# A change to a kernel

A Trainium2 kernel in raw Bass. Each change is traced through the code before it is run; then its result is given, and at the end why.

## The inputs

The reference program's inputs, by name, type and shape:

~~~text
L0_attn_u: float32 [8, 512, 128]
L0_attn_dt: float32 [64]
L0_attn_A: float32 [64]
L0_attn_Bmat: float32 [128, 64]
L0_attn_C: float32 [64, 128]
L0_attn_D: float32 [128]
L0_attn_norm_w: float32 [128]
L0_ffn_w_red: float32 [128, 16]
L0_ffn_wg: float32 [8, 16]
L0_ffn_W1: float32 [8, 128, 256]
L0_ffn_b1: float32 [8, 256]
L0_ffn_W2: float32 [8, 256, 128]
L0_ffn_b2: float32 [8, 128]
L0_c: float32 [8, 128]
L0_wmod: float32 [128, 768]
L1_attn_Wq: float32 [1024, 128]
L1_attn_Wk: float32 [1024, 128]
L1_attn_Wv: float32 [1024, 128]
L1_attn_Wlr: float32 [32, 128]
L1_attn_Wbeta: float32 [32, 128]
L1_attn_Wo: float32 [128, 1024]
L1_attn_W_in_init: float32 [1, 64, 16, 64]
L1_attn_W_out_init: float32 [1, 64, 16, 64]
L1_ffn_Wg: float32 [128, 8]
L1_ffn_W1: float32 [8, 128, 512]
L1_ffn_b1: float32 [8, 512]
L1_ffn_W2: float32 [8, 512, 128]
L1_ffn_b2: float32 [8, 128]
L1_c: float32 [8, 128]
L1_wmod: float32 [128, 768]
~~~

## The kernel

This version passes the check below. Parts that the changes do not touch are left out, as marked.

~~~python
from contextlib import ExitStack
import concourse.bass as bass
from concourse import mybir
ALU = mybir.AluOpType
ACT = mybir.ActivationFunctionType
AX_X = mybir.AxisListType.X
F32 = mybir.dt.float32
BF16 = mybir.dt.bfloat16
I32 = mybir.dt.int32
ds = bass.ds
P = 128
B, L, C = 8, 512, 128
BP = B // 2
CH = 64
NC = L // CH
T = BP * NC
W8 = NC * C
S = 64
E = 8
F0 = 256
F1 = 512
CAP = 256
H, D = 16, 64
HP = H // 2
HD = H * D
TILES0 = T + E
GRP = 4
ACT_TILES = 5
FRONT_NORMS = ((0, 0), (0, 1), (0, 2), (0, 3), (1, 0), (1, 1), (1, 2), (1, 3))
LN_EPS, RMS_EPS = 1e-5, 1e-6
BASE_LR, BASE_WD = 0.001, 0.9
SA, CA, GA, SB, CB, GB = range(6)
class Chain:
    def __init__(self, eng, sem):
        self.eng, self.sem, self.base, self.k = eng, sem, 0, 0
    def link(self, ins):
        ins.then_inc(self.sem, 1)
        self.k += 1
        self.eng.wait_ge(self.sem, self.base + self.k)
    def enter(self, i, per):
        self.outer, self.per = self.base + self.k, per
        self.base, self.k = self.outer + i * per, 0
    def step(self):
        assert self.k == self.per, (self.k, self.per)
        self.base, self.k = self.outer, 0
    def leave(self, n):
        if self.k:
            self.step()
        self.base = self.outer + n * self.per
def program(nc, A):
    ctx = ExitStack()
    with ctx:
        def sb(name, shape, dt=F32):
            return ctx.enter_context(nc.sbuf_tensor(name, shape, dt))
        def sem(name):
            return ctx.enter_context(nc.semaphore(name))
        x_sb = sb("x_sb", [P, T * C])
        mod = [sb(f"mod{l}", [P, BP * 6 * C]) for l in range(2)]
        ident = sb("ident", [P, P])
        ones_f = sb("ones_f", [P, P])
        hT = sb("hT", [P, (T + 1) * P])
        w_qkv = sb("w_qkv", [P, 3 * HD])
        w_o = sb("w_o", [P, HP * C])
        small = sb("small", [P, 512])
        masks = sb("masks", [P, 4 * P], BF16)
        before, before_own, all_ones, own_ones = (masks[:, n * P:(n + 1) * P] for n in range(4))
        iota_b = sb("iota_b", [P, CAP], BF16)
        consts = sb("consts", [P, 128])
        iota_t, first_w, edges, tile_no = (consts[:, a:b] for a, b in ((0, 40), (40, 48), (56, 88), (88, 120)))
        part_no, batch_bit = consts[:, 120:121], consts[:, 121:122]
        arena = sb("arena", [P, 31744])
        def view(at, n, dt=F32):
            v = arena[:, at:at + n]
            return v if dt is F32 else v.bitcast(dt)
        sums, var, rstd = small[:, 0:T], small[:, 32:32 + T], small[:, 64:64 + T]
        ln_eps, rms_eps = small[:, 96:97], small[:, 97:98]
        dt2, a2, dts, decay = (small[:, 98 + n:99 + n] for n in range(4))
        dt_terms = small[:, 102:106]
        mod_cols = [small[:, 448 + 32 * l:480 + 32 * l] for l in range(2)]
        psum = ctx.enter_context(nc.psum_tensor("psum", [P, 4096], F32))
        ps = [psum[:, 1024 * i:1024 * (i + 1)] for i in (0, 2, 1, 3)]
        xc = view(0, T * C)
        xn = [[view(2048 * k + 1024 * u, W8) for u in range(2)] for k in range(2)]
        h_rows = [view(4096 + 1024 * u, W8) for u in range(2)]
        sq = view(6144, W8)
        rms, ups = ([view(7168 + 1024 * k + L * u, L) for u in range(2)] for k in range(2))
        stats = view(9216, 6 * T)
        xs = [view(9472 + 1024 * u, W8) for u in range(2)]
        a_bc = view(11520, L)
        spread = view(12032, 3 * T)
        states = [view(19712 + L * u, L) for u in range(2)]
        nb, bmat, normw = view(20736, S), view(20800, S), view(20864, 1)
        cmat, d_bc = view(20880, C), view(23024, C)
        c_gated, d_gated = ([view(21008 + 512 * k + C * bp, C) for bp in range(BP)] for k in range(2))
        gate_sign, gate_size = (view(22032 + 496 * n, 496) for n in range(2))
        ct, cth = view(23408, 16), view(23424, 16)
        st = [view(28672 + 512 * l, 512) for l in range(2)]
        wm = [view(29696 + 768 * l, 768) for l in range(2)]
        w1a, w2a, b1a, b2a = view(12288, E * F0), view(14336, E * F0), view(16384, E * F0), view(18432, E * C)
        logits, shifted, e_exp, pick, onehot, cum, rank = (view(19456 + 256 * n, T * E) for n in range(7))
        onehot_b = view(21504, T * E // 2, BF16)
        n_cmp = view(21632, 320)
        tile_hot = view(21952, T * 40)
# ... lines 104 to 139 left out
        h_dram = [nc.dram_tensor(f"h_rows{f}", (B * L, C), F32, kind="Internal").ap() for f in range(2)]
        o_dram = nc.dram_tensor("o_rows", (TILES0 * P, C), F32, kind="Internal").ap()
        y_dram = nc.dram_tensor("y_rows", (P + 2 * B * L, C), F32, kind="Internal").ap()
        group_stats, group_mv, group_rstd, group_bias = (small[:, a:b] for a, b in ((0, 24), (24, 32), (32, 36), (36, 40)))
        qk = [view(2048 * u, 2048) for u in range(2)]
        th = [view(4096 + 1024 * u, 1024) for u in range(2)]
# ... lines 146 to 157 left out
        w_out = [view(24576 + 2048 * bp, 1024) for bp in range(BP)]
        y_gated = small[:, 128:256]
        z_max = small[:, 256:288]
        z_sum, z_rec = ([small[:, 288 + 64 * k + 32 * u:320 + 64 * k + 32 * u] for u in range(2)] for k in range(2))
        s_sum = small[:, 416:432]
        phase_end, passed = sem("phase_end"), sem("passed")
        x_in = [sem(f"x_in{bp}") for bp in range(BP)]
# ... lines 165 to 172 left out
        ln_scaled, h_ready = sem("ln_scaled"), sem("h_ready")
        a0_exp, a0_par, a0_sq, a0_up, a0_rms, a0_rec, a0_scaled, a0_scan, a0_spread, a0_y, a0_gates, a0_shifted, a0_added = (
            sem("a0_" + n) for n in ("exp", "par", "sq", "up", "rms", "rec", "scaled", "scan", "spread", "y", "gates", "shifted", "added"))
        a1_w, wlb_in = sem("a1_w"), sem("wlb_in")
# ... lines 177 to 205 left out
        def tiles(ap, i, n=NC):
            return ap[:, ds(i * (n * C), n * C)].rearrange("p (t c) -> p t c", c=C)
        def mod_of(l, bp, j):
            return mod[l][:, ds(bp * (6 * C) + j * C, C)]
        def over_tiles(ap, n=NC):
            return ap.unsqueeze(1).to_broadcast([P, n, C])
        def finish(eng, n):
            eng.drain().then_inc(phase_end, 1)
            eng.wait_ge(phase_end, 5 * n)
        def after(eng, sem, n):
            if n > 0:
                eng.wait_ge(sem, n)
        def tile_of(t):
            return t % BP * NC + t // BP
        def slot(r, j):
            return 4 * (j // 2) + 2 * r + j % 2
        def apart(eng):
            eng.sem_inc(passed, 1)
        def experts_of(eng, g):
            four = eng.value_load(t_exp_i[0:1, ds(g, 1)], min_val=0, max_val=E ** GRP - 1)
            return [((four >> (3 * t)) & (E - 1)).with_bounds(min_val=0, max_val=E - 1) for t in range(GRP)]
        @block.sync
        def _(sp):
            col = lambda v: v.rearrange("(a b) -> a b", b=1)
            row = lambda v: v.rearrange("(a b) -> a b", a=1)
            def load_x(bp):
                for be in range(2):
                    sp.dma_start(x_sb[be * CH:(be + 1) * CH, bp * W8:(bp + 1) * W8].rearrange("p (t c) -> p t c", c=C),
                                 A["L0_attn_u"][2 * bp + be].rearrange("(t p) c -> p t c", p=CH)).then_inc(x_in[bp], 16)
# ... lines 235 to 245 left out
            for be in range(2):
                sp.dma_start(cmat[be * S:be * S + S], A["L0_attn_C"]).then_inc(a0_in, 16)
            sp.dma_start(d_bc, row(A["L0_attn_D"]).to_broadcast([P, C])).then_inc(a0_in, 16)
            load_x(2)
            sp.dma_start(wg_s[0:E, :], A["L0_ffn_wg"]).then_inc(gw, 16)
# ... lines 251 to 254 left out
            sp.dma_start(w2a.rearrange("r (e j c) -> r e j c", e=E, j=2),
                         A["L0_ffn_W2"].rearrange("e (j r) c -> r e j c", r=P)).then_inc(f0_w, 16)
            sp.dma_start(b1a, A["L0_ffn_b1"].rearrange("(a e) f -> a (e f)", a=1).to_broadcast([P, E * F0])).then_inc(f0_w, 16)
            sp.dma_start(b2a, A["L0_ffn_b2"].rearrange("(a e) f -> a (e f)", a=1).to_broadcast([P, E * C])).then_inc(f0_w, 16)
            for n, w in enumerate(("Wq", "Wk", "Wv")):
                sp.dma_start(w_qkv[:, n * HD:(n + 1) * HD], A[f"L1_attn_{w}T"]).then_inc(a1_w, 16)
# ... lines 261 to 265 left out
            def load_w_in(bp):
                for be in range(2):
                    half = slice(be * 512, be * 512 + 512)
                    for r in range(2):
                        sp.dma_start(w_in[bp][r * D:(r + 1) * D, half].rearrange("d (p c) -> d p c", c=D),
                                     A["W_inT"].rearrange("(p r) d c -> r d p c", r=2)[r]).then_inc(w_set, 16)
# ... lines 272 to 306 left out
            for n in range(2 * BP):
                r0 = P + n * NC * P
                sp.dma_start(y_dram[r0:r0 + NC * P, :].rearrange("(t p) c -> p t c", p=P),
                             hT[:, T * P:(T + 1) * P].unsqueeze(1).to_broadcast([P, NC, C])).then_inc(y_zeroed, 16)
            finish(sp, 4)
            sp.dma_start(wg1, A["L1_ffn_Wg"]).then_inc(gw, 16)
            sp.dma_start(b1t, A["L1_b1_cols"]).then_inc(f1_b, 16)
            sp.dma_start(b2b, A["L1_ffn_b2"].rearrange("(a e) f -> a (e f)", a=1).to_broadcast([P, E * C])).then_inc(f1_b, 16)
            def expert_weights(e, u):
                sp.dma_start(w1s[u], A["L1_ffn_W1"].rearrange("e c f -> (e c) f")[ds(e * C, C), :]).then_inc(f1_w[u], 16)
# ... lines 317 to 327 left out
                    e = i * 2 + u
                    sp.wait_ge(h_mm, e + (TILES0 - 1))
                    expert_weights(e, u)
            finish(sp, 6)
            for bp in range(BP):
                for k in range(2):
                    r0 = P + k * B * L + bp * NC * P
                    sp.dma_start(back1[:, (2 * bp + k) * W8:(2 * bp + k + 1) * W8].rearrange("p (t c) -> p t c", c=C),
                                 y_dram[r0:r0 + NC * P, :].rearrange("(t p) c -> p t c", p=P)).then_inc(y_in[bp], 16)
            for b in range(B):
                bp, be = divmod(b, 2)
                sp.wait_ge(x_final, bp + 1)
                sp.dma_start(A["out"][b].rearrange("(t p) c -> p t c", p=CH),
                             x_sb[be * CH:(be + 1) * CH, bp * W8:(bp + 1) * W8].rearrange("p (t c) -> p t c", c=C)
                             ).then_inc(out_sem, 16)
            finish(sp, 7)
            sp.wait_ge(out_sem, 16 * B)
        @block.gpsimd
        def _(pool):
            chain = Chain(pool, pool_step)
            chain.link(pool.memset(ident[:, :], 0.0))
            chain.link(pool.memset(ones_f[:, :], 1.0))
            chain.link(pool.memset(ln_eps, LN_EPS))
            chain.link(pool.memset(rms_eps, RMS_EPS))
            chain.link(pool.memset(hT[:, T * P:(T + 1) * P], 0.0))
            chain.link(pool.affine_select(out=ident[:, :], in_=ident[:, :], compare_op=ALU.not_equal, fill=1.0, base=0,
                               pattern=[[-1, P]], channel_multiplier=1))
            chain.link(pool.memset(masks[:, :], 1.0))
            chain.link(pool.memset(part_no, 0.0))
            chain.link(pool.affine_select(out=masks[:, 0:2 * P].rearrange("q (k p) -> q k p", k=2), in_=masks[:, 0:2 * P].rearrange("q (k p) -> q k p", k=2),
                               compare_op=ALU.is_gt, fill=0.0, base=0, pattern=[[0, 2], [1, P]], channel_multiplier=-1))
            chain.link(pool.memset(before_own[0:CH, CH:P], 0.0))
            chain.link(pool.memset(own_ones[0:CH, CH:P], 0.0))
            chain.link(pool.memset(own_ones[CH:P, 0:CH], 0.0))
            imprecise = dict(allow_small_or_imprecise_dtypes=True)
            chain.link(pool.iota(iota_b[:, :], pattern=[[1, CAP]], base=0, channel_multiplier=0, **imprecise))
            chain.link(pool.iota(iota_t, pattern=[[1, 40]], base=0, channel_multiplier=0, **imprecise))
            chain.link(pool.iota(first_w, pattern=[[-1, E]], base=E, channel_multiplier=0, **imprecise))
            chain.link(pool.iota(edges, pattern=[[P, T]], base=0, channel_multiplier=0, **imprecise))
            chain.link(pool.iota(tile_no, pattern=[[1, T]], base=0, channel_multiplier=0, **imprecise))
            chain.link(pool.iota(part_no, pattern=[[0, 1]], base=0, channel_multiplier=1, **imprecise))
            chain.link(pool.memset(batch_bit[0:CH], 0.0))
            chain.link(pool.memset(batch_bit[CH:P], 1.0))
            pool.sem_inc(consts_made, 1)
            for u in range(2):
                chain.link(pool.memset(xs[u], 0.0))
                pool.sem_inc(o_stored[u], 16)
            pool.sem_inc(consts_made, 1)
            for k, bp in FRONT_NORMS:
                pool.wait_ge(fr_rates[k], bp + 1)
                after(pool, fr_turned[k], bp - 1)
                for t in range(ACT_TILES, NC):
                    n = bp * NC + t
                    last = pool.tensor_scalar(xn[k][bp % 2][:, t * C:(t + 1) * C], x_sb[:, n * C:(n + 1) * C],
                                              rstd[:, n:n + 1], sums[:, n:n + 1], ALU.mult, ALU.add)
                last.then_inc(fr_normed_too[k], 1)
            finish(pool, 1)
            def add_shift(l, j):
                with pool.Fori(0, BP) as bp:
                    pool.wait_ge(ln_scaled, bp + 1)
                    pool.tensor_tensor(tiles(xc, bp), tiles(xc, bp), over_tiles(mod_of(l, bp, j)), ALU.add).then_inc(h_ready, 1)
            def rows_of(table, n):
                return bass.IndirectOffsetOnAxis(ap=table[:, n:n + 1], axis=0)
            def gather_back(n):
                c, bp = divmod(n, BP)
                after(pool, group_taken, c - 1)
                apart(pool)
                pool.indirect_dma_start(back[c % 2][:, bp * C:(bp + 1) * C], None, o_dram[:, :], rows_of(slot_i, bp * NC + c),
                                        bounds_check=TILES0 * P - 1, oob_is_err=False).then_inc(back_in[c % 2], 16)
            finish(pool, 2)
            for u in range(2):
                pool.wait_ge(h_stored[u], 32)
            for g in range(TILES0 // GRP):
                u = g % 2
                pool.wait_ge(x_turned, g + 1)
                apart(pool)
                for t in range(GRP):
                    pool.indirect_dma_start(gx[u][:, t * C:(t + 1) * C], None, h_dram[0][:, :], rows_of(ids_i, g * GRP + t),
                                            bounds_check=B * L - 1, oob_is_err=False).then_inc(gathered[u], 16)
            finish(pool, 3)
            pool.tensor_copy(eye[0:D, :], ident[0:D, 0:D])
# ... lines 409 to 413 left out
            def decay(w, k, t, done):
                w4 = w[t % BP].rearrange("r (b p c) -> r b p c", b=2, c=D)
                d4 = wd[:, tile_of(t) * 32:tile_of(t) * 32 + 32].rearrange("r (b k p) -> r k b p", b=2, k=2)[:, k]
                pool.tensor_tensor(w4, w4, d4.unsqueeze(3).to_broadcast([P, 2, HP, D]), ALU.mult).then_inc(done, 1)
            def decay_out(t):
                pool.wait_ge(pe_ow, t + 1)
                after(pool, wout_new, t - 3)
                decay(w_out, 1, t, wout_dec)
            def decay_in(t):
                pool.wait_ge(pe_z, 2 * t + 2)
                after(pool, win_new, t - 3)
                decay(w_in, 0, t, win_dec)
            def rate(x, k, t, done):
                x3 = x.rearrange("r (h d) -> r h d", d=D)
                pool.tensor_tensor(x3, x3, lr[:, tile_of(t) * 32 + k * H:tile_of(t) * 32 + k * H + H].unsqueeze(2).to_broadcast([P, H, D]),
                                   ALU.mult).then_inc(done, 1)
            def scale_v(t):
                pool.wait_ge(vtok_out, t + 1)
                pool.wait_ge(group_rates, t // BP + 1)
                rate(v_tok[t % 2], 1, t, v_scaled)
            def scale_k(t):
                pool.wait_ge(ktok_out, t + 1)
                rate(k_tok, 0, t, k_scaled)
            def normalise_p(t, k, done):
                pool.wait_ge(z_summed, t + 1)
                z4 = zs[t % 2].rearrange("r (s k b n) -> r s k b n", s=8, k=2, b=2)[:, :, k]
                r3 = z_rec[t % 2].rearrange("r (s k b) -> r s k b", s=8, k=2)[:, :, k]
                pool.tensor_tensor(z4, z4, r3.unsqueeze(3).to_broadcast([P, 8, 2, CH]), ALU.mult).then_inc(done, 1)
            def make_g(t):
                pool.wait_ge(am_done, t + 1)
                pool.tensor_tensor(g_tok, g_tok, p_tok, ALU.mult).then_inc(g_done, 1)
            def add_y(t):
                pool.wait_ge(y_scaled, t + 1)
                x = x_sb[:, tile_of(t) * C:(tile_of(t) + 1) * C]
                pool.tensor_tensor(x, x, y_gated, ALU.add).then_inc(x_added, 1)
# ... lines 449 to 471 left out
            def fetch_rows(e):
                pool.wait_ge(x_turned, e + (TILES0 // GRP + 1))
                apart(pool)
                for t in range(2):
                    pool.indirect_dma_start(gx1[e % 2][:, t * C:(t + 1) * C], None, h_dram[1][:, :], rows_of(ids_i, e + E * t),
                                            bounds_check=B * L - 1, oob_is_err=False).then_inc(gathered[e % 2], 16)
            def scatter_rows(e, t):
                pool.indirect_dma_start(y_dram[:, :], rows_of(ids_i, e + (2 * E + E * t)), o1_st[e % 2][:, t * C:(t + 1) * C], None,
                                        bounds_check=P + 2 * B * L - 1, oob_is_err=False).then_inc(y_scattered[e % 2], 16)
# ... lines 481 to 502 left out
        def _(act):
            act.wait_ge(c_in, 32)
            act.activation(cth, ct, ACT.Tanh, scale=0.5).then_inc(cond_tanh, 1)
            act.wait_ge(dt_in, 64)
            act.activation(dt_terms[:, 0:1], dt2, ACT.Exp, scale=-1.0).then_inc(a0_exp, 1)
            act.wait_ge(a0_par, 1)
            act.activation(decay, dt_terms[:, 3:4], ACT.Exp, scale=-1.0).then_inc(a0_exp, 1)
            act.wait_ge(consts_made, 1)
            def root(k, bp):
                a, b = bp * NC, (bp + 1) * NC
                act.wait_ge(fr_var[k], bp + 1)
                act.activation(rstd[:, a:b], var[:, a:b], ACT.Sqrt, bias=ln_eps, scale=1.0 / C).then_inc(fr_std[k], 1)
            def norm(k, bp):
                act.wait_ge(fr_rates[k], bp + 1)
                after(act, fr_turned[k], bp - 1)
                for t in range(ACT_TILES):
                    n = bp * NC + t
                    last = act.activation(xn[k][bp % 2][:, t * C:(t + 1) * C], x_sb[:, n * C:(n + 1) * C], ACT.Identity,
                                          scale=rstd[:, n:n + 1], bias=sums[:, n:n + 1])
                last.then_inc(fr_normed[k], 1)
            def columns_out(l):
                act.wait_ge(mod_mm, 1 + (2 * BP + 1) * l)
                act.activation(mod_cols[l], ps[1][:, 0:32], ACT.Copy).then_inc(mod_out, 1)
            def modulation_out(l, bp):
                act.wait_ge(mod_mm, 2 + BP * l + bp)
                act.activation(mod[l][:, bp * 6 * C:(bp + 1) * 6 * C], ps[(2 if l == 0 else 0) + bp % 2][:, 0:6 * C], ACT.Copy
                               ).then_inc(mod_out, 1)
            def first_hT(bp):
                act.wait_ge(cols_set, 1)
                act.wait_ge(fr_turned[0], bp + 1)
                for be in range(2):
                    b = 2 * bp + be
                    last = act.activation(hT[:, bp * W8 + be * L:bp * W8 + (be + 1) * L], ps[bp % 2][:, be * L:(be + 1) * L], ACT.Identity,
                                          scale=mod_cols[0][:, b:b + 1], bias=mod_cols[0][:, B + b:B + b + 1])
                last.then_inc(fr_hT[0], 1)
                after(act, a0_up, bp)
                for be in range(2):
                    b = 2 * bp + be
                    last = act.activation(sq[:, be * L:(be + 1) * L], ps[bp % 2][:, be * L:(be + 1) * L], ACT.Square,
                                          scale=mod_cols[0][:, b:b + 1], bias=mod_cols[0][:, B + b:B + b + 1])
                last.then_inc(a0_sq, 1)
            def rms_root(bp):
                act.wait_ge(a0_up, bp + 1)
                after(act, a0_scaled, bp - 1)
                act.activation(rms[bp % 2], ps[2][:, L:2 * L], ACT.Sqrt, bias=rms_eps, scale=1.0 / C).then_inc(a0_rms, 1)
            def spread_states(bp):
                u = bp % 2
                act.wait_ge(a0_scan, bp + 1)
                after(act, a0_y, bp - 1)
                for be in range(2):
                    half = slice(be * S, be * S + S)
                    last = act.activation(xs[u][half, :].rearrange("r (t e n) -> r t e n", e=2, n=CH)[:, :, be, :],
                                          states[u][half, :].rearrange("r (t n) -> r t n", n=CH), ACT.Copy)
                last.then_inc(a0_spread, 1)
            def second_hT(bp):
                act.wait_ge(fr_turned[1], bp + 1)
                for be in range(2):
                    b = 2 * bp + be
                    last = act.activation(hT[:, bp * W8:(bp + 1) * W8].rearrange("c (t e n) -> c e t n", e=2, n=CH)[:, be],
                                          ps[0][:, be * L:(be + 1) * L].rearrange("c (t n) -> c t n", n=CH), ACT.Identity,
                                          scale=mod_cols[0][:, 2 * B + b:2 * B + b + 1], bias=mod_cols[0][:, 3 * B + b:3 * B + b + 1])
                last.then_inc(fr_hT[1], 1)
            def rows_back(bp):
                act.wait_ge(fr_back, bp + 1)
                after(act, h_stored[bp % 2], 16 * (bp // 2))
                act.activation(h_rows[bp % 2].rearrange("p (t r c) -> p r t c", r=2, c=C // 2),
                               ps[1].rearrange("p (r t c) -> p r t c", r=2, c=C // 2), ACT.Copy).then_inc(fr_rows, 1)
            columns_out(0)
            root(0, 0)
# ... lines 572 to 581 left out
            act.wait_ge(gw, 33)
            act.activation(wg_n[0:E, 0:1], wg_t[0:E, 0:1], ACT.Sqrt).then_inc(gw, 1)
            root(0, 2)
            norm(0, 2)
# ... lines 586 to 620 left out
            def normalise():
                act.wait_ge(fr_var[0], BP + 1)
                act.activation(rstd, var, ACT.Sqrt, bias=ln_eps, scale=1.0 / C).then_inc(fr_std[0], 1)
                act.wait_ge(fr_rates[0], BP + 1)
                with act.Fori(0, BP) as bp:
                    for t in range(ACT_TILES):
                        last = act.activation(xc[:, ds(bp * W8 + t * C, C)], x_sb[:, ds(bp * W8 + t * C, C)], ACT.Identity,
                                              scale=rstd[:, ds(bp * NC + t, 1)], bias=sums[:, ds(bp * NC + t, 1)])
                    last.then_inc(fr_normed[0], 1)
            def out_of_turn():
                with act.Fori(0, 2) as i:
                    for u in range(2):
                        bp = i * 2 + u
                        act.wait_ge(fr_turned[0], bp + (BP + 1))
                        act.activation(hT[:, ds(bp * W8, W8)], ps[u][:, :], ACT.Copy).then_inc(fr_hT[0], 1)
# ... lines 636 to 640 left out
            def group_root(c):
                act.wait_ge(group_var, c + 1)
                after(act, group_normed, c)
                act.activation(group_rstd, group_mv.rearrange("p (b k) -> p b k", k=2)[:, :, 1], ACT.Sqrt, bias=ln_eps).then_inc(group_std, 1)
            def group_norm(c):
                act.wait_ge(group_rated, c + 1)
                after(act, group_turned, c)
                for bp in range(BP):
                    t = bp * NC + c
                    last = act.activation(group_x[:, bp * C:(bp + 1) * C], x_sb[:, t * C:(t + 1) * C], ACT.Identity,
                                          scale=group_rstd[:, bp:bp + 1], bias=group_bias[:, bp:bp + 1])
                last.then_inc(group_normed, 1)
            def group_hT_out(c):
                act.wait_ge(group_turned, c + 1)
                for b in range(B):
                    bp, be = divmod(b, 2)
                    at = (bp * NC + c) * P + be * CH
                    last = act.activation(hT[:, at:at + CH], ps[1][:, 512 + b * CH:512 + (b + 1) * CH], ACT.Identity,
                                          scale=mod_cols[1][:, b:b + 1], bias=mod_cols[1][:, B + b:B + b + 1])
                last.then_inc(group_hT, 1)
            def group_tanh_of(c):
                act.wait_ge(group_tok, c + 1)
                after(act, group_summed, c)
                act.activation(t_tok, ps[1 if c else 0][:, 512:768], ACT.Tanh, scale=0.5).then_inc(group_tanh, 1)
            def v_out(t):
                act.wait_ge(pe_pv, t + 1)
                after(act, pe_a, t - 1)
                act.activation(vT[t % 2], ps[0], ACT.Copy).then_inc(vT_out, 1)
            def v_tok_out(t):
                act.wait_ge(pe_vt, t + 1)
                after(act, pe_gout, t - 1)
                act.activation(by_pairs(v_tok[t % 2]), by_halves(ps[1]), ACT.Copy).then_inc(vtok_out, 1)
            def q_tanh(t):
                act.wait_ge(pe_pq, t + 1)
                after(act, silu_q, t)
                act.activation(th[0], ps[1], ACT.Tanh, scale=0.5).then_inc(tanh_q, 1)
            def k_tanh(t):
                act.wait_ge(pe_pk, t + 1)
                after(act, silu_k, t)
                act.activation(th[1], ps[3], ACT.Tanh, scale=0.5).then_inc(tanh_k, 1)
            def exponentials(t, jh):
                z = zs[t % 2][:, jh * 1024:(jh + 1) * 1024]
                act.wait_ge(z_centered, 2 * t + jh + 1)
                act.activation(z, z, ACT.Exp, scale=0.5).then_inc(z_exp, 1)
            def p_tok_out(t):
                act.wait_ge(pe_pt, t + 1)
                after(act, g_done, t)
                after(act, pe_gout, t)
                act.activation(by_pairs(p_tok), by_halves(ps[3]), ACT.Copy).then_inc(ptok_out, 1)
            def k_tok_out(t):
                act.wait_ge(pe_kt, t + 1)
                after(act, pe_gin, t)
                act.activation(by_pairs(k_tok), by_halves(ps[2]), ACT.Copy).then_inc(ktok_out, 1)
            def by_pairs(x):
                return x.rearrange("r (p k d) -> r k p d", k=2, d=D)
            def by_halves(x):
                return x.rearrange("r (k p d) -> r k p d", k=2, d=D)
            def w_outT_out(t):
                act.wait_ge(pe_wt, t + 1)
                after(act, pe_a, t)
                act.activation(w_outT, ps[2], ACT.Copy).then_inc(woutT_out, 1)
            def oT_of(t):
                act.wait_ge(pe_ow, t + 1)
                after(act, pe_y, t)
                act.activation(oT, ps[0], ACT.Copy).then_inc(oT_out, 1)
# ... lines 706 to 748 left out
            with act.Fori(0, E // 2) as i:
                for u in range(2):
                    e = i * 2 + u
                    act.wait_ge(h_mm, e + (TILES0 + 1))
                    for j in range(4):
                        last = act.activation(hg1[u][:, j * 256:(j + 1) * 256], ps[1 + u][:, j * 256:(j + 1) * 256],
                                              ACT.Gelu_apprx_tanh, bias=b1t[:, ds(e * 4 + j, 1)])
                    last.then_inc(hg_ready, 1)
            finish(act, 6)
            for bp in range(BP):
                act.wait_ge(y_in[bp], 32)
                for t in range(NC):
                    at = (2 * bp + 1) * W8 + t * C
                    last = act.activation(back1[:, at:at + C], back1[:, at:at + C], ACT.Copy,
                                          scale=wk[:, T + bp * NC + t:T + bp * NC + t + 1])
                last.then_inc(y_second, 1)
            finish(act, 7)
        @block.vector
        def _(dve):
# ... lines 768 to 776 left out
                last.then_inc(fr_measured[k], 1)
                dve.wait_ge(fr_measured[k], bp + 1)
                s3 = stats.rearrange("p (t s) -> p s t", s=6)[:, :, a:b]
                diff, both = spread[:, T + a:T + b], spread[:, 2 * T + a:2 * T + b]
                dve.tensor_tensor(sums[:, a:b], s3[:, 1, :], s3[:, 4, :], ALU.add)
                dve.tensor_tensor(both, s3[:, 2, :], s3[:, 5, :], ALU.add)
                chain.link(dve.tensor_tensor(diff, s3[:, 1, :], s3[:, 4, :], ALU.subtract))
                chain.link(dve.tensor_tensor(diff, diff, diff, ALU.mult))
                dve.scalar_tensor_tensor(var[:, a:b], diff, C / 4.0, both, ALU.mult, ALU.add).then_inc(fr_var[k], 1)
            def rates(k, bp):
                a, b = bp * NC, (bp + 1) * NC
                dve.wait_ge(fr_std[k], bp + 1)
                chain.link(dve.reciprocal(rstd[:, a:b], rstd[:, a:b]))
                dve.scalar_tensor_tensor(sums[:, a:b], sums[:, a:b], -0.5, rstd[:, a:b], ALU.mult, ALU.mult).then_inc(fr_rates[k], 1)
            def hold_gate(l, j):
                g = mod[l][:, :].rearrange("p (b j c) -> p b j c", j=6, c=C)[:, :, j, :]
                for half in (slice(0, 2), slice(2, 4)):
                    h = g[:, half]
                    t3, t4 = (x[:, 0:2 * C].rearrange("p (b c) -> p b c", c=C) for x in (gate_sign, gate_size))
                    chain.link(dve.tensor_scalar(t3, h, 0.0, 2.0, ALU.is_ge, ALU.mult))
                    chain.link(dve.scalar_tensor_tensor(t4, h, -1.0, h, ALU.mult, ALU.max))
                    chain.link(dve.tensor_scalar(t4, t4, 0.25, None, ALU.max))
                    chain.link(dve.scalar_tensor_tensor(h, t3, -1.0, t4, ALU.add, ALU.mult))
            def scale_up(bp):
                dve.wait_ge(a0_rms, bp + 1)
                dve.reciprocal(rms[bp % 2], rms[bp % 2]).then_inc(a0_rec, 1)
                dve.wait_ge(a0_rec, bp + 1)
                after(dve, a0_scan, bp - 1)
                dve.tensor_tensor(ups[bp % 2], ps[2][:, 0:L], rms[bp % 2], ALU.mult).then_inc(a0_scaled, 1)
            def scan(bp):
                u = bp % 2
                dve.wait_ge(a0_scaled, bp + 1)
                after(dve, a0_spread, bp - 1)
                dve.tensor_tensor_scan(states[u], a_bc, ups[u], 0.0, ALU.mult, ALU.add).then_inc(a0_scan, 1)
            def add_d(bp):
                dve.wait_ge(fr_normed[0], bp + 1)
                dve.wait_ge(fr_normed_too[0], bp + 1)
                dve.tensor_tensor(tiles(x_sb, bp), tiles(x_sb, bp), over_tiles(d_gated[bp]), ALU.add).then_inc(a0_shifted, 1)
            def add_y0(bp):
                dve.wait_ge(a0_y, bp + 1)
                dve.wait_ge(a0_shifted, bp + 1)
                dve.tensor_tensor(tiles(x_sb, bp), tiles(x_sb, bp), ps[3][:, :].rearrange("p (t c) -> p t c", c=C), ALU.add
                                  ).then_inc(a0_added, 1)
            measure(0, 0)
            dve.wait_ge(cond_tanh, 1)
            chain.link(dve.scalar_tensor_tensor(cth, cth, 1.0, ct, ALU.add, ALU.mult))
            for l in range(2):
                dve.tensor_scalar(st[l].rearrange("k (b n) -> k b n", n=CH),
                                  cth[:, 8 * l:8 * l + 8].unsqueeze(2).to_broadcast([P, B, CH]), 0.5, None, ALU.mult
                                  ).then_inc(cond_spread, 1)
            dve.wait_ge(a0_exp, 1)
            chain.link(dve.tensor_scalar(dt_terms[:, 1:2], dt_terms[:, 0:1], 1.0, None, ALU.add))
            chain.link(dve.reciprocal(dts, dt_terms[:, 1:2]))
            chain.link(dve.scalar_tensor_tensor(dt_terms[:, 2:3], a2, -1.0, a2, ALU.mult, ALU.max))
            dve.tensor_tensor(dt_terms[:, 3:4], dt_terms[:, 2:3], dts, ALU.mult).then_inc(a0_par, 1)
# ... lines 832 to 838 left out
            dve.wait_ge(a0_exp, 2)
            chain.link(dve.tensor_copy(a_bc, decay.to_broadcast([P, L])))
            chain.link(dve.tensor_scalar(cmat, cmat, dts, None, ALU.mult))
            rates(0, 1)
# ... lines 843 to 856 left out
            chain.link(dve.tensor_scalar(wg_t[0:E, 1:2], wg_n[0:E, 0:1], 1e-4, None, ALU.max))
            chain.link(dve.reciprocal(wg_t[0:E, 2:3], wg_t[0:E, 1:2]))
            dve.tensor_scalar(wg_n[0:E, :], wg_s[0:E, :], wg_t[0:E, 2:3], None, ALU.mult).then_inc(gw, 1)
            add_d(0)
# ... lines 861 to 888 left out
            def logits_out(f, dst):
                dve.wait_ge(lg_mm, f + 1)
                at = 0 if f else L
                dve.tensor_copy(dst, ps[2][:, at:at + T * E]).then_inc(lg_out, 1)
            te = lambda ap: ap.rearrange("p (t e) -> p t e", e=E)
            over_e = lambda ap: ap.unsqueeze(2).to_broadcast([P, ap.shape[1], E])
            over_t = lambda ap, n=T: ap.unsqueeze(1).to_broadcast([P, n, ap.shape[1]])
            logits_out(0, logits)
            finish(dve, 1)
# ... lines 898 to 941 left out
            dve.tensor_tensor(r3[:, :, 0, :], t3, tile_no.unsqueeze(2).to_broadcast([P, T, 40]), ALU.mult)
            dve.tensor_scalar(r3[:, :, 1, :], t3, part_no, None, ALU.mult).then_inc(rhs_ready, 1)
            with dve.Fori(0, T // 8) as i:
                dve.tensor_tensor(r_hot[:, ds(i * (8 * P), 8 * P)].rearrange("p (t s) -> p t s", s=P), over_t(iota_b[:, 0:P], 8),
                                  row_f[:, ds(i * 8, 8)].unsqueeze(2).to_broadcast([P, 8, P]), ALU.is_equal).then_inc(hot_made, 1)
            dve.wait_ge(ids_mm, 1)
            chain.link(dve.tensor_copy(id_f, ps[2][:, 0:80]))
# ... lines 949 to 960 left out
            def add_bias1(g):
                of = experts_of(dve, g)
                for t, e in enumerate(of):
                    dve.wait_ge(h_mm, g * GRP + (t // 2 * 2 + 2))
                    dve.tensor_tensor(hb[:, t * F0:(t + 1) * F0], ps[1][:, t * F0:(t + 1) * F0], b1a[:, ds(e * F0, F0)],
                                      ALU.add).then_inc(hb_ready, 1)
            def turned_out(g):
                dve.wait_ge(hg_turned, g + 1)
                dve.tensor_copy(hgT, ps[2][:, :]).then_inc(hgT_ready, 1)
            def add_bias2(g, u, n):
                of = experts_of(dve, g)
                dve.wait_ge(o_stored[u], n * 16 + 16)
                dve.wait_ge(o_mm, g * GRP + GRP)
                for t, e in enumerate(of):
                    dve.tensor_tensor(o_st[u][:, t * C:(t + 1) * C], ps[3][:, t * C:(t + 1) * C], b2a[:, ds(e * C, C)],
                                      ALU.add).then_inc(o_ready, 1)
            def rows_out(g):
                dve.wait_ge(x_turned, g + 3)
                dve.tensor_copy(xg, ps[0][:, 0:GRP * C]).then_inc(xg_ready, 1)
# ... lines 980 to 996 left out
            def group_take(c):
                b3 = back[c % 2].rearrange("p (b c) -> p b c", c=C)
                of_tiles = score.rearrange("p (b t) -> p b t", t=NC)[:, :, c].unsqueeze(2).to_broadcast([P, BP, C])
                gates = mod[0][:, :].rearrange("p (b j c) -> p b j c", j=6, c=C)[:, :, GB, :]
                dve.wait_ge(back_in[c % 2], c // 2 * 64 + 64)
                chain.link(dve.tensor_tensor(b3, b3, of_tiles, ALU.mult))
                chain.link(dve.tensor_tensor(b3, b3, gates, ALU.mult))
                dve.tensor_tensor(x4[:, :, c, :], x4[:, :, c, :], b3, ALU.add).then_inc(group_taken, 1)
# ... lines 1005 to 1014 left out
            def group_rate(c):
                dve.wait_ge(group_std, c + 1)
                chain.link(dve.reciprocal(group_rstd, group_rstd))
                mv = group_mv.rearrange("p (b k) -> p b k", k=2)
                dve.scalar_tensor_tensor(group_bias, mv[:, :, 0], -1.0, group_rstd, ALU.mult, ALU.mult).then_inc(group_rated, 1)
# ... lines 1020 to 1031 left out
            def q_silu(t):
                dve.wait_ge(tanh_q, t + 1)
                after(dve, pe_z, 2 * t - 2)
                dve.scalar_tensor_tensor(qk[t % 2][:, 0:1024], th[0], 1.0, ps[1], ALU.add, ALU.mult).then_inc(silu_q, 1)
            def k_silu(t):
                dve.wait_ge(tanh_k, t + 1)
                after(dve, pe_z, 2 * t - 2)
                after(dve, pe_kt, t - 1)
                dve.scalar_tensor_tensor(qk[t % 2][:, 1024:2048], th[1], 1.0, ps[3], ALU.add, ALU.mult).then_inc(silu_k, 1)
            def maxima(t, jh):
                dve.wait_ge(pe_z, 2 * t + jh + 1)
                dve.tensor_reduce(z_max[:, 16 * jh:16 * jh + 16], h3(ps[2 + jh]), AX_X, ALU.max).then_inc(z_maxed, 1)
            def centre(t, jh):
                dve.wait_ge(z_maxed, 2 * t + jh + 1)
                after(dve, pe_pt, t - 1)
                after(dve, pe_ow, t - 1)
                dve.tensor_tensor(h3(zs[t % 2][:, jh * 1024:(jh + 1) * 1024]), h3(ps[2 + jh]),
                                  z_max[:, 16 * jh:16 * jh + 16].unsqueeze(2).to_broadcast([P, 16, CH]), ALU.subtract).then_inc(z_centered, 1)
            def add_up(t, jh):
                dve.wait_ge(z_exp, 2 * t + jh + 1)
                dve.tensor_reduce(z_sum[t % 2][:, 16 * jh:16 * jh + 16], h3(zs[t % 2][:, jh * 1024:(jh + 1) * 1024]), AX_X, ALU.add
                                  ).then_inc(z_added, 1)
            def invert(t):
                dve.wait_ge(z_added, 2 * t + 2)
                after(dve, pk_norm, t - 1)
                after(dve, pq_norm, t - 1)
                dve.reciprocal(z_rec[t % 2], z_sum[t % 2]).then_inc(z_summed, 1)
            def weigh(t):
                dve.wait_ge(pe_a, t + 1)
                dve.wait_ge(ptok_out, t + 1)
                after(dve, pe_gin, t)
                dve.tensor_tensor(g_tok, p_tok, ps[0], ALU.mult).then_inc(pa_done, 1)
            def mean(t):
                dve.wait_ge(pa_done, t + 1)
                dve.tensor_reduce(s_sum, h3(g_tok), AX_X, ALU.add).then_inc(s_done, 1)
            def difference(t):
                dve.wait_ge(s_done, t + 1)
                dve.tensor_tensor(h3(g_tok), h3(ps[0]), s_sum.unsqueeze(2).to_broadcast([P, H, D]), ALU.subtract).then_inc(am_done, 1)
            def update_out(t):
                dve.wait_ge(pe_gout, t + 1)
                dve.wait_ge(wout_dec, t + 1)
                dve.tensor_tensor(w_out[t % BP], w_out[t % BP], ps[1], ALU.add).then_inc(wout_new, 1)
            def update_in(t):
                dve.wait_ge(pe_gin, t + 1)
                dve.wait_ge(win_dec, t + 1)
                dve.tensor_tensor(w_in[t % BP], w_in[t % BP], ps[0], ALU.add).then_inc(win_new, 1)
            def gate_y(t):
                dve.wait_ge(pe_y, t + 1)
                after(dve, x_added, t)
                dve.tensor_tensor(y_gated, ps[1][:, 0:C], mod_of(1, t % BP, GA), ALU.mult).then_inc(y_scaled, 1)
# ... lines 1082 to 1222 left out
            with dve.Fori(0, 2 * T // 8) as n:
                dve.tensor_tensor(pos_hot[:, ds(n * (8 * P), 8 * P)].rearrange("p (t s) -> p t s", s=P), over_t(iota_b[:, 0:P], 8),
                                  row1[:, ds(n * 8, 8)].unsqueeze(2).to_broadcast([P, 8, P]), ALU.is_equal).then_inc(hot_made, 1)
            dve.wait_ge(ids_mm, 2)
            id3 = id_f[:, 0:32].rearrange("p (j m) -> p j m", j=2)
# ... lines 1228 to 1238 left out
            def slot_rows_out(e):
                dve.wait_ge(x_turned, e + (TILES0 // GRP + 3))
                dve.tensor_copy(xg1, ps[0][:, 0:2 * C]).then_inc(xg_ready, 1)
            def results_out(e, u):
                dve.wait_ge(o1_free, e + 1)
                dve.wait_ge(o_mm, e + (TILES0 + 1))
                dve.tensor_tensor(o1_st[u].rearrange("p (t c) -> p t c", c=C),
                                  ps[3][:, u * 512:u * 512 + 2 * C].rearrange("p (t c) -> p t c", c=C),
                                  over_tiles(b2b[:, ds(e * C, C)], 2), ALU.add).then_inc(o_ready, 1)
# ... lines 1248 to 1268 left out
        def _(pe):
            def rows_half(r):
                return slice(r * CH, r * CH + CH)
            def columns(l):
                pe.wait_ge(wm_in[l], 16)
                pe.wait_ge(cond_spread, l + 1)
                for k, j in enumerate((CA, SA, CB, SB)):
                    mm = pe.matmul(ps[1][:, k * B:(k + 1) * B], wm[l][:, j * C:(j + 1) * C],
                                   st[l].rearrange("k (b n) -> k b n", n=CH)[:, :, 0], start=True, stop=True)
                mm.then_inc(mod_mm, 1)
            def modulation(l, bp):
                out = ps[(2 if l == 0 else 0) + bp % 2]
                for a, b in ((0, 512), (512, 768)):
                    mm = pe.matmul(out[:, a:b], st[l][:, bp * P:(bp + 1) * P], wm[l][:, a:b], start=True, stop=True)
                mm.then_inc(mod_mm, 1)
# ... lines 1284 to 1300 left out
            def read_states(bp):
                pe.wait_ge(a0_spread, bp + 1)
                after(pe, a0_added, bp)
                for t in range(NC):
                    mm = pe.matmul(ps[3][:, t * C:(t + 1) * C], xs[bp % 2][:, t * P:(t + 1) * P], c_gated[bp], start=True, stop=True)
                mm.then_inc(a0_y, 1)
# ... lines 1307 to 1335 left out
            pe.matmul(ps[3][:, 512:512 + E], wred_t[0:16, :], wg_t[0:16, :], start=True, stop=True).then_inc(gw, 1)
            pe.wait_ge(a0_rms, 1)
            up_and_squares(1)
            pe.wait_ge(gw, 39)
# ... lines 1340 to 1342 left out
            turn_rows(0, 3, ps[1])
            pe.wait_ge(a0_rms, 2)
            up_and_squares(2)
            read_states(1)
            pe.wait_ge(a0_sq, 3)
            turn_rows(1, 0, ps[0])
            pe.wait_ge(a0_rms, 3)
            up_and_squares(3)
            read_states(2)
            pe.wait_ge(a0_rms, 4)
            back_and_gate(0)
            pe.wait_ge(fr_hT[1], 1)
# ... lines 1355 to 1366 left out
            def turn(bp):
                pe.wait_ge(h_ready, bp + 1)
                if bp >= 2:
                    pe.wait_ge(fr_hT[0], bp + (BP - 1))
                for t in range(NC):
                    mm = pe.transpose(ps[bp % 2][:, t * P:(t + 1) * P], xc[:, bp * W8 + t * C:bp * W8 + (t + 1) * C], ident[:, :])
                mm.then_inc(fr_turned[0], 1)
# ... lines 1374 to 1402 left out
            def turn_x(g, u, n):
                pe.wait_ge(gathered[u], n * (16 * GRP) + 16 * GRP)
                for t in range(GRP):
                    mm = pe.transpose(ps[0][:, t * P:(t + 1) * P], gx[u][:, t * C:(t + 1) * C], ident[:, :])
                mm.then_inc(x_turned, 1)
            def first_product(g):
                of = experts_of(pe, g)
                pe.wait_ge(xg_ready, g + 1)
                for t, e in enumerate(of):
                    pe.matmul(ps[1][:, t * F0:(t + 1) * F0], xg[:, t * P:(t + 1) * P], w1a[:, ds(e * F0, F0)],
                              start=True, stop=True).then_inc(h_mm, 1)
            def turn_hidden(g):
                pe.wait_ge(hg_ready, g + 1)
                for t in range(2 * GRP):
                    mm = pe.transpose(ps[2][:, t * P:(t + 1) * P], hb[:, t * P:(t + 1) * P], ident[:, :])
                mm.then_inc(hg_turned, 1)
# ... lines 1419 to 1442 left out
            def group_turn(c):
                pe.wait_ge(group_normed, c + 1)
                for bp in range(BP):
                    mm = pe.transpose(ps[1][:, 512 + bp * P:512 + (bp + 1) * P], group_x[:, bp * C:(bp + 1) * C], ident[:, :])
                mm.then_inc(group_turned, 1)
            def group_tokens(c):
                pe.wait_ge(group_hT, c + 1)
                for bp in range(BP):
                    at = (bp * NC + c) * P
                    mm = pe.matmul(ps[1 if c else 0][:, 512 + bp * 64:512 + (bp + 1) * 64], hT[:, at:at + P], w_lb, start=True, stop=True)
                mm.then_inc(group_tok, 1)
# ... lines 1454 to 1463 left out
            def project(t, j, bank, done):
                at = tile_of(t) * P
                for p in range(HP):
                    mm = pe.matmul(ps[bank][:, p * P:(p + 1) * P], w_qkv[:, j * HD + p * P:j * HD + (p + 1) * P], hT[:, at:at + P],
                                   start=True, stop=True)
                mm.then_inc(done, 1)
            def half(q):
                return slice(q * D, q * D + D)
            def col(*at):
                n = 0
                for k, size in at:
                    n = n * size + k
                return slice(n * D, n * D + D)
            def heads(js):
                for j in js:
                    for e in range(2):
                        for be in range(2):
                            for r in range(2):
                                yield j, e, be, r, r ^ e, 2 * j + e, slot(r, j)
            def pairs(js):
                for j in js:
                    for be in range(2):
                        for e in range(2):
                            for r in range(2):
                                yield j, e, be, r, r ^ e, 2 * j + e, slot(r, j)
            def turn_halves(out, of, at):
                for n in range(HP):
                    for r in range(2):
                        mm = pe.transpose(out[:, col((r, 2), (n, HP))], of[half(r), at(n):at(n) + P], eye[half(r), :])
                return mm
            def states_turn(t):
                for j in range(4):
                    for be in range(2):
                        for q in range(2):
                            at = (be * 8 + 2 * j) * D
                            mm = pe.transpose(ps[2][:, col((q, 2), (j, 4), (be, 2))], w_out[t % BP][half(q), at:at + P], eye[half(q), :])
                mm.then_inc(pe_wt, 1)
            def states_q(t):
                for j, e, be, r, q, p, s in pairs(range(4)):
                    at = s * 256 + be * D
                    mm = pe.matmul(ps[0][half(r), col((q, 2), (j, 4), (be, 2))], w_out[t % BP][half(q), col((be, 2), (j, 4), (r, 2))],
                                   zs[t % 2][half(q), at:at + D], start=True, stop=True)
                mm.then_inc(pe_ow, 1)
            def y_of(t):
                pe.wait_ge(oT_out, t + 1)
                for n in range(HP):
                    mm = pe.matmul(ps[1][:, 0:C], oT[:, n * P:(n + 1) * P], w_o[:, n * C:(n + 1) * C], start=(n == 0), stop=(n == HP - 1))
                mm.then_inc(pe_y, 1)
            def grad_in(t):
                pe.wait_ge(g_done, t + 1)
                pe.wait_ge(k_scaled, t + 1)
                for j, e, be, r, q, p, s in heads(range(4)):
                    mm = pe.matmul(ps[0][half(r), col((be, 2), (p, HP))], k_tok[half(be), col((p, HP), (r, 2))],
                                   g_tok[half(be), col((r, 2), (j, 4), (q, 2))], start=True, stop=True)
                mm.then_inc(pe_gin, 1)
            def grad_out(t):
                pe.wait_ge(ptok_out, t + 1)
                pe.wait_ge(v_scaled, t + 1)
                for j, e, be, r, q, p, s in heads(range(4)):
                    mm = pe.matmul(ps[1][half(q), col((be, 2), (j, 4), (r, 2))], p_tok[half(be), col((r, 2), (j, 4), (q, 2))],
                                   v_tok[t % 2][half(be), col((p, HP), (r, 2))], start=True, stop=True)
                mm.then_inc(pe_gout, 1)
            def k_turn(t):
                pe.wait_ge(silu_k, t + 1)
                turn_halves(ps[2], qk[t % 2], lambda p: 1024 + p * P).then_inc(pe_kt, 1)
            def p_turn(t):
                pe.wait_ge(pk_norm, t + 1)
                turn_halves(ps[3], zs[t % 2], lambda n: slot(n // 4, n % 4) * 256 + P).then_inc(pe_pt, 1)
            def v_turn(t):
                pe.wait_ge(vT_out, t + 1)
                turn_halves(ps[1], vT[t % 2], lambda p: p * P).then_inc(pe_vt, 1)
            def a_of(t):
                pe.wait_ge(woutT_out, t + 1)
                pe.wait_ge(oT_out, t + 1)
                for j, e, be, r, q, p, s in heads(range(4)):
                    mm = pe.matmul(ps[0][half(be), col((r, 2), (j, 4), (q, 2))], vT[t % 2][half(r), col((p, HP), (be, 2))],
                                   w_outT[half(r), col((q, 2), (j, 4), (be, 2))], start=True, stop=True)
                mm.then_inc(pe_a, 1)
            def logits_of(t, jh):
                after(pe, win_new, t - 3)
                x4 = qk[t % 2].rearrange("r (k p b n) -> r k p b n", k=2, p=HP, b=2)
                for j, e, be, r, q, p, s in pairs((2 * jh, 2 * jh + 1)):
                    out = ps[2 + jh].rearrange("r (s k b n) -> r s k b n", s=4, k=2, b=2)[half(q), s % 4, :, be, :]
                    mm = pe.matmul(out, w_in[t % BP][half(r), col((be, 2), (p, HP))], x4[half(r), :, p, be, :], start=True, stop=True)
                mm.then_inc(pe_z, 1)
# ... lines 1549 to 1659 left out
            def turn_slots(e, u, n):
                pe.wait_ge(gathered[u], n * 32 + (16 * TILES0 // 2 + 32))
                for t in range(2):
                    mm = pe.transpose(ps[0][:, t * P:(t + 1) * P], gx1[u][:, t * C:(t + 1) * C], ident[:, :])
                mm.then_inc(x_turned, 1)
            def slots_first(e, u, n):
                pe.wait_ge(f1_w[u], n * 16 + 16)
                pe.wait_ge(xg_ready, e + (g0 + 1))
                for j in range(4):
                    mm = pe.matmul(ps[1 + u][:, j * 256:(j + 1) * 256], w1s[u][:, j * P:(j + 1) * P], xg1, start=True, stop=True)
                mm.then_inc(h_mm, 1)
# ... lines 1671 to 1692 left out
INS = ["L0_attn_u", "L0_attn_dt", "L0_attn_A", "L0_attn_Bmat", "L0_attn_C", "L0_attn_D", "L0_attn_norm_w",
# ... lines 1694 to 1711 left out
def kernel(**inputs):
# ... lines 1713 to 1717 left out
    A = {n: nc.dram_tensor(f"in_{n}", a.shape, mybir.dt.from_np(a.dtype), kind="ExternalInput").ap()
         for n, a in arrays.items()}
    A["out"] = nc.dram_tensor("out_x", (B, L, C), F32, kind="ExternalOutput").ap()
# ... lines 1721 to 1724 left out
~~~

## The check

Each version is built for the chip and then run in the instruction-level simulator with its race detector on. The run must end, and the outputs must be finite and agree with the reference within bounds. A version can fail by a data race, a semaphore race, a deadlock, NaN or inf, wrong values, a read of memory that it has not written, or a refusal by the build. The simulator fills memory that was never written with NaN and refuses most reads of bytes that still belong to an earlier tile.

## Change 1, to the kernel above

~~~diff
--- before.py
+++ after.py
@@ -76,6 +76,7 @@
         ln_eps, rms_eps = small[:, 96:97], small[:, 97:98]
         dt2, a2, dts, decay = (small[:, 98 + n:99 + n] for n in range(4))
         dt_terms = small[:, 102:106]
+        half_less = small[:, 106:107]
         mod_cols = [small[:, 448 + 32 * l:480 + 32 * l] for l in range(2)]
         psum = ctx.enter_context(nc.psum_tensor("psum", [P, 4096], F32))
         ps = [psum[:, 1024 * i:1024 * (i + 1)] for i in (0, 2, 1, 3)]
@@ -349,6 +350,7 @@
             chain.link(pool.memset(ones_f[:, :], 1.0))
             chain.link(pool.memset(ln_eps, LN_EPS))
             chain.link(pool.memset(rms_eps, RMS_EPS))
+            chain.link(pool.memset(half_less, -0.5))
             chain.link(pool.memset(hT[:, T * P:(T + 1) * P], 0.0))
             chain.link(pool.affine_select(out=ident[:, :], in_=ident[:, :], compare_op=ALU.not_equal, fill=1.0, base=0,
                                pattern=[[-1, P]], channel_multiplier=1))
@@ -373,6 +375,9 @@
                 chain.link(pool.memset(xs[u], 0.0))
                 pool.sem_inc(o_stored[u], 16)
             pool.sem_inc(consts_made, 1)
+            def invert_rms(bp):
+                pool.wait_ge(a0_rms, bp + 1)
+                pool.tensor_tensor(rms[bp % 2], rms[bp % 2], half_less.to_broadcast([P, L]), ALU.pow).then_inc(a0_rec, 1)
             for k, bp in FRONT_NORMS:
                 pool.wait_ge(fr_rates[k], bp + 1)
                 after(pool, fr_turned[k], bp - 1)
@@ -381,6 +386,12 @@
                     last = pool.tensor_scalar(xn[k][bp % 2][:, t * C:(t + 1) * C], x_sb[:, n * C:(n + 1) * C],
                                               rstd[:, n:n + 1], sums[:, n:n + 1], ALU.mult, ALU.add)
                 last.then_inc(fr_normed_too[k], 1)
+                if (k, bp) in ((0, 2), (0, 3)):
+                    invert_rms(bp - 2)
+                if (k, bp) == (0, 3):
+                    invert_rms(2)
+                if (k, bp) == (1, 0):
+                    invert_rms(3)
             finish(pool, 1)
             def add_shift(l, j):
                 with pool.Fori(0, BP) as bp:
@@ -544,7 +555,7 @@
             def rms_root(bp):
                 act.wait_ge(a0_up, bp + 1)
                 after(act, a0_scaled, bp - 1)
-                act.activation(rms[bp % 2], ps[2][:, L:2 * L], ACT.Sqrt, bias=rms_eps, scale=1.0 / C).then_inc(a0_rms, 1)
+                act.activation(rms[bp % 2], ps[2][:, L:2 * L], ACT.Identity, bias=rms_eps, scale=1.0 / C).then_inc(a0_rms, 1)
             def spread_states(bp):
                 u = bp % 2
                 act.wait_ge(a0_scan, bp + 1)
@@ -798,8 +809,6 @@
                     chain.link(dve.tensor_scalar(t4, t4, 0.25, None, ALU.max))
                     chain.link(dve.scalar_tensor_tensor(h, t3, -1.0, t4, ALU.add, ALU.mult))
             def scale_up(bp):
-                dve.wait_ge(a0_rms, bp + 1)
-                dve.reciprocal(rms[bp % 2], rms[bp % 2]).then_inc(a0_rec, 1)
                 dve.wait_ge(a0_rec, bp + 1)
                 after(dve, a0_scan, bp - 1)
                 dve.tensor_tensor(ups[bp % 2], ps[2][:, 0:L], rms[bp % 2], ALU.mult).then_inc(a0_scaled, 1)
~~~

### Trace

**Step 1. The hunks in order.**
- Names: `half_less = small[:, 106:107]`, one new fp32 column.
- Pool constants: one `memset(half_less, -0.5)` linked on `pool_step`.
- Pool: `invert_rms(bp)` waits on `a0_rms`, rewrites `rms[bp % 2]` with `ALU.pow`, and increments `a0_rec`.
- Pool loop: `invert_rms(0)` follows (0,2); `invert_rms(1)` and `(2)` follow (0,3); `invert_rms(3)` follows (1,0).
- Act: `rms_root` changes from `Sqrt` to `Identity`, reading `ps[2][:, L:2L]`.
- Vector: `scale_up` loses its `a0_rms` wait and its reciprocal, and keeps the `a0_rec` wait.

**Step 2. Does column 106 collide?** `dt_terms` is 102:106, so it ends at column 105. `rms_eps` is 97 and the four after it are 98 to 101. `y_gated` starts at 128. The group statistics lie in 0:40, and the other printed slices of `small` lie at 128 and above. Column 106 is free among the printed names. Lines 104 to 139 and 146 to 157 are left out, so a hidden slice cannot be excluded, but nothing printed touches it.

**Step 3. Who writes `half_less` before its first read?** The memset goes through `chain.link`, which does `then_inc(self.sem, 1)` and then `wait_ge(base + k)` on Pool. Every later Pool instruction is issued after the memset has completed. The reader is Pool itself, so the Trainium skill's GPSIMD warning about consecutive Pool instructions is met by that wait. The extra link shifts the later `pool_step` values by one, and the `Chain` object counts them itself through `self.k`. Other engines use `consts_made`, whose two increments remain.

**Step 4. Are the operands legal?** `rms` is `view(7168 + 1024 * k + L * u, L)` with k = 0: SBUF at 7168 and 7680, 512 columns each. `half_less` is SBUF, broadcast to `[P, 512]` as the code does with `decay.to_broadcast([P, L])`. Pool therefore touches no PSUM, which the Trainium skill's "PSUM — Partial Sum Buffer" page forbids. Act still does the PSUM read. `Identity` with a pointer bias is already used in `norm`. The skill does not say whether `pow` is accepted by this engine's elementwise instruction; no printed line refuses it. This stays a residual risk for the build.

**Step 5. Are the values the same?** Before: sqrt(sum/128 + 1e-6), then a reciprocal. After: sum/128 + 1e-6 raised to -0.5. The base is a mean of squares plus 1e-6, hence positive, so there is no NaN from a negative base and no division by zero. `scale_up` multiplies by the same quantity in exact arithmetic.

**Step 6. Is `rms` ordered between three engines?** For bp = 0: Act writes slot 0 and raises `a0_rms` to 1. Pool waits for 1, rewrites slot 0 and raises `a0_rec` to 1. Vector waits for 1, reads slot 0 and raises `a0_scaled` to 1.
For bp = 2: Act must reuse slot 0. `after(act, a0_scaled, bp - 1)` waits for 1, which follows Vector's read and, through `a0_rec`, Pool's access.
For bp = 3: the wait is `a0_scaled` >= 2, covering slot 1 of bp = 1.
Pool's in-place operation reads and writes the same partitions and elements. No `rms` race remains.

**Step 7. What went with the removed wait?** Vector reads `ps[2][:, 0:L]`, written by PE. The old order was `a0_up`, Act, `a0_rms`, Vector. Now it is `a0_up`, Act, `a0_rms`, Pool, `a0_rec`, Vector, still a chain of completion increments. The Act read is columns 512 to 1023, another 2 KiB bank than columns 0 to 511, so the two do not meet in a bank.

**Step 8. Can `a0_rec` be met by the wrong increment?** In the printed lines Pool is its only source after the change, and its calls run 0, 1, 2, 3 in program order. Each waits for its own `a0_rms` level: 1, 2, 3, 4. The counts match.

**Step 9. Can Pool stall in a cycle?** Pool's sequence is: (0,0), (0,1), (0,2), invert 0, (0,3), invert 1, invert 2, (1,0), invert 3, (1,1) and on.
- Invert 0 needs `a0_rms` 1, from `up_and_squares(0)`, which precedes the later PE items. Norm (0,3) now waits behind it. PE waits `a0_rms` 1 before `turn_rows(0, 3, ps[1])` anyway, so this adds no reverse edge.
- Invert 2 needs `a0_rms` 3, from `up_and_squares(2)`. On PE that comes after `turn_rows(0, 3, ps[1])`, whose Pool share precedes invert 2, and before `turn_rows(1, 0, ps[0])`, whose Pool share follows. The direction agrees.
- PE's `read_states(1)` stands before `turn_rows(1, 0)` and needs `a0_spread` 2, hence `a0_rec` 2, which is invert 1, earlier on Pool.
- Invert 3 needs `up_and_squares(3)`, which follows `turn_rows(1, 0)` on PE. Pool's (1,0) is before invert 3. The direction agrees.

**Step 10. Does Vector's queue close a cycle?** `scale_up(0)` now needs Pool's (0,2), hence `fr_rates[0]` 3, so `rates(0, 2)` must precede `scale_up(0)` on Vector. Likewise `rates(0, 3)` must precede `scale_up(1)`, and `rates(1, 0)` must precede `scale_up(3)`. If `turn_rows(1, 0)` consumes the (1,0) rows, the last is forced by the passing order: it stands before `up_and_squares(3)` on PE, and `scale_up(3)` needs that product. The first two lie in left-out lines 843 to 856 and 861 to 888. Printed lines show `rates(0, 1)` early and the `wg` work next; on Act `root(0, 2)` follows the `wg` square root. The placement of the inverts after (0,2) and (0,3) fits such an order but does not prove it.

**Step 11. Act's queue.** A `second_hT(0)` ahead of `rms_root(2)` would stall, since it needs Pool's (1,0), behind invert 2. PE's wait on `fr_hT[1]` comes only after `a0_rms` 4, which fits `second_hT` being late; the Act lines are left out. Spreads of bp = 1 need only invert 1, already done.

**Step 12. Forecast.** No certain fault appears. The riskiest new access is Pool's in-place rewrite of `rms[bp % 2]`, closed by `pool.wait_ge(a0_rms, bp + 1)` and Act's `after(act, a0_scaled, bp - 1)`. What remains is a deadlock from the unseen Vector or Act order, then a refusal of `pow`. The likelier outcome is a pass.

Verdict before the run: it passes the check (chance of passing: 73 in 100).

### Result

The version passed the check. It also gave the right result on a Trainium2 chip.

## Why change 1 passed

A near version deadlocked:

~~~text
DeadlockException: Deadlock detected!
simulate(): machine quiescent with 22 timeline(s) still parked — deadlock:
  core 0 I-131: parked on SemWait { wait: SyncWait { sync_type: semaphore, id: 128, ant_name: Some("fr_rows"), wait_mode: sem_ge_imm, wait_value: Some(1), wait_reg: None }, receive_overhead_ns: 0 }
  core 0 I-1584: parked on SemWait { wait: SyncWait { sync_type: semaphore, id: 142, ant_name: Some("a0_up"), wait_mode: sem_ge_imm, wait_value: Some(2), wait_reg: None }, receive_overhead_ns: 8 }
[cut]
~~~

From that version to this one:

~~~diff
--- before.py
+++ after.py
@@ -77,4 +77,5 @@
         dt2, a2, dts, decay = (small[:, 98 + n:99 + n] for n in range(4))
         dt_terms = small[:, 102:106]
+        half_less = small[:, 106:107]
         mod_cols = [small[:, 448 + 32 * l:480 + 32 * l] for l in range(2)]
         psum = ctx.enter_context(nc.psum_tensor("psum", [P, 4096], F32))
@@ -350,4 +351,5 @@
             chain.link(pool.memset(ln_eps, LN_EPS))
             chain.link(pool.memset(rms_eps, RMS_EPS))
+            chain.link(pool.memset(half_less, -0.5))
             chain.link(pool.memset(hT[:, T * P:(T + 1) * P], 0.0))
             chain.link(pool.affine_select(out=ident[:, :], in_=ident[:, :], compare_op=ALU.not_equal, fill=1.0, base=0,
@@ -376,6 +378,5 @@
             def invert_rms(bp):
                 pool.wait_ge(a0_rms, bp + 1)
-                r3 = rms[bp % 2].rearrange("p (k n) -> p k n", n=P)
-                pool.tensor_tensor(r3, ones_f.unsqueeze(1).to_broadcast([P, L // P, P]), r3, ALU.divide).then_inc(a0_rec, 1)
+                pool.tensor_tensor(rms[bp % 2], rms[bp % 2], half_less.to_broadcast([P, L]), ALU.pow).then_inc(a0_rec, 1)
             for k, bp in FRONT_NORMS:
                 pool.wait_ge(fr_rates[k], bp + 1)
@@ -386,4 +387,10 @@
                                               rstd[:, n:n + 1], sums[:, n:n + 1], ALU.mult, ALU.add)
                 last.then_inc(fr_normed_too[k], 1)
+                if (k, bp) in ((0, 2), (0, 3)):
+                    invert_rms(bp - 2)
+                if (k, bp) == (0, 3):
+                    invert_rms(2)
+                if (k, bp) == (1, 0):
+                    invert_rms(3)
             finish(pool, 1)
             def add_shift(l, j):
@@ -549,5 +556,5 @@
                 act.wait_ge(a0_up, bp + 1)
                 after(act, a0_scaled, bp - 1)
-                act.activation(rms[bp % 2], ps[2][:, L:2 * L], ACT.Sqrt, bias=rms_eps, scale=1.0 / C).then_inc(a0_rms, 1)
+                act.activation(rms[bp % 2], ps[2][:, L:2 * L], ACT.Identity, bias=rms_eps, scale=1.0 / C).then_inc(a0_rms, 1)
             def spread_states(bp):
                 u = bp % 2
~~~

The version most easily breaks at `a0_rec`. The change takes its only printed producer, the Vector reciprocal, out of `scale_up`, but keeps `dve.wait_ge(a0_rec, bp + 1)`. What keeps it right is the four calls in the `FRONT_NORMS` loop: `invert_rms(bp - 2)` for 0 and 1, `invert_rms(2)` and `invert_rms(3)`. Each ends in `.then_inc(a0_rec, 1)`, so levels 1 to 4 are met.

In the near version those calls are absent. The diff only adds them and shows no call removed. `invert_rms` was defined and, by the printed lines, never called, so `a0_rec` stayed 0 and `scale_up(0)` would park.

The message shows I-131 parked on `fr_rows` >= 1 and I-1584 on `a0_up` >= 2. Both are likely downstream: without `scale_up(0)` there is no `a0_scaled`, and no scan or spread. The cut list does not print the wait on `a0_rec`, and the waits inside `up_and_squares` are left out.

The rule comes from the code: every wait needs an increment that some engine actually issues. The calls must also sit where Pool's earlier shares do not depend on them; the passing run covers that order, which the near version does not test.

The trace in hindsight. The forecast was right. Step 8 decided it: calls 0 to 3 supply `a0_rec` 1 to 4. Step 9 then found the placement acyclic on the printed PE lines.

Step 2 is false in "the other printed slices of `small` lie at 128 and above": `sums`, `var`, `rstd` and `ln_eps` occupy 0:32, 32:64, 64:96 and 96:97. Column 106 is still free among printed names.

Steps 10 and 11 rested on left-out Vector and Act order. The pass settles that doubt, and the build's acceptance of `pow` on Pool in step 4; the reported chip result also shows that it ran correctly there. Step 12's remaining deadlock doubt is closed as well.

To carry over. When a semaphore's producer moves to another engine, check that the new helper is actually called once per waited level, and that each call stands after the work its inputs need and before the work that waits on its result.
